# A change to a kernel

A Trainium2 kernel in raw Bass. Each change is traced through the code before it is run; then its result is given, and at the end why.

## The inputs

From the reference program:

~~~python
kernel_name = 'mk_perceiver_d2_seqx_r8_ce5e40'
~~~

The reference program's inputs, by name, type and shape:

~~~text
x: float32 [8, 64, 256]
ctx_2048: float32 [8, 128, 256]
L0_xattn_Wq: float32 [256, 256]
L0_xattn_bq: float32 [256]
L0_xattn_Wkv: float32 [256, 512]
L0_xattn_bkv: float32 [512]
L0_xattn_Wp: float32 [256, 256]
L0_xattn_bp: float32 [256]
L0_attn_Wq: float32 [256, 2048]
L0_attn_Wk: float32 [256, 2048]
L0_attn_Wv: float32 [256, 2048]
L0_attn_Wo: float32 [2048, 256]
L0_attn_lambda_init: float32 [16]
L0_ffn_w_gate: float32 [256, 8]
L0_ffn_w_gate_up: float32 [8, 256, 256]
L0_ffn_w_down: float32 [8, 128, 256]
L0_ffn_w_sh_gate_up: float32 [256, 1024]
L0_ffn_w_sh_down: float32 [512, 256]
L1_xattn_q_w: float32 [256, 2048]
L1_xattn_q_b: float32 [2048]
L1_xattn_k_w: float32 [256, 2048]
L1_xattn_k_b: float32 [2048]
L1_xattn_v_w: float32 [256, 2048]
L1_xattn_v_b: float32 [2048]
L1_xattn_ki_w: float32 [256, 2048]
L1_xattn_ki_b: float32 [2048]
L1_xattn_vi_w: float32 [256, 2048]
L1_xattn_vi_b: float32 [2048]
L1_xattn_o_w: float32 [2048, 256]
L1_xattn_o_b: float32 [256]
L1_xattn_nq_s: float32 [2048]
L1_xattn_nkt_s: float32 [2048]
L1_xattn_nki_s: float32 [2048]
L1_attn_W_latent: float32 [256, 128]
L1_attn_b_latent: float32 [128]
L1_attn_W_d: float32 [256, 2048]
L1_attn_b_d: float32 [2048]
L1_attn_W_proj: float32 [2048, 256]
L1_attn_b_proj: float32 [256]
L1_ffn_Wg: float32 [8, 256]
L1_ffn_w1: float32 [8, 704, 256]
L1_ffn_w3: float32 [8, 704, 256]
L1_ffn_w2: float32 [8, 256, 704]
~~~

## The kernel

This version passes the check below. Parts that the changes do not touch are left out, as marked.

~~~python
from contextlib import ExitStack
import numpy as np
import concourse.bass as bass
from concourse import mybir
ALU = mybir.AluOpType
ACT = mybir.ActivationFunctionType
AX = mybir.AxisListType
F32 = mybir.dt.float32
F32R = mybir.dt.float32r
BF16 = mybir.dt.bfloat16
I16 = mybir.dt.int16
P = 128
D = 256
C2 = D // P
B, T = 8, 64
NT = B * T // P
NTOK = B * T
S = 128
NKT = B
H = 16
HD0 = 16
# ... lines 22 to 27 left out
LN255 = float(np.log(255.0))
RING = 4
SENT = -3.0e38
WA, WB = 768, 512
L0A = (0, 16, 768, 256)
# ... lines 33 to 37 left out
QB, KB, VB, NQ, NK, DB = 0, 16, 32, 48, 64, 80
# ... lines 39 to 50 left out
def build(nc, x_in, ctx_in, w_x0, w_l0a, w_l0f, w_l1p, w_l1x, w_l1a, w_l1f, gates, vecs, rows, ident_in, mask_in, rope_in, rotm_in, wl_in, out):
    with ExitStack() as top:
        def sem(name):
            return top.enter_context(nc.semaphore(name))
        def sb(name, shape, dt=F32, ctx=top):
            return ctx.enter_context(nc.sbuf_tensor(name, shape, dt))
        ps = top.enter_context(nc.psum_tensor("ps", [P, 8, 512], F32))
# ... lines 58 to 67 left out
        ident_bf = sb("ident_bf", [P, P], BF16)
# ... lines 69 to 82 left out
        wb_lo = sb("wb_lo", [P, 2, WB], F32R)
        ctx = sb("ctx", [P, NKT, D])
        soft = sb("soft", [P, 3, 512])
        st, pr = soft[:, 0, :], soft[:, 1:3, :]
        rms = sb("rms", [P, NKT + NT])
        mx = sb("mx", [P, 8])
# ... lines 89 to 94 stand in the diff
        wl = sb("wl", [P, C2, HD])
        wl_hi = sb("wl_hi", [P, C2, HD], F32R)
        wl_lo = sb("wl_lo", [P, C2, HD], F32R)
        loaded = [sem("ctx_loaded"), sem("ident_loaded"), sem("x_loaded"), sem("wkv_loaded"), sem("wqp_loaded"), sem("row_loaded")]
        set_up = sem("set_up")
        passed_pool, passed_pe = sem("passed_pool"), sem("passed_pe")
        ct_t, ct_hi_done, ct_lo_done, wx_split = sem("ct_t"), sem("ct_hi_done"), sem("ct_lo_done"), sem("wx_split")
        consts = sem("consts")
        a_loaded = [sem("a_loaded_0"), sem("a_loaded_1")]
        b_loaded = [sem("b_loaded_0"), sem("b_loaded_1")]
        a_hi, b_hi = sem("a_hi"), sem("b_hi")
        a_split, b_split = sem("a_split"), sem("b_split")
        a_used, b_used = sem("a_used"), sem("b_used")
# ... lines 108 to 114 stand in the diff
        la = {n: sem("la_" + n) for n in ("whi", "wlo", "lt", "lte", "late", "rot", "dve", "kr", "krot", "q", "qe", "s", "se", "sh", "e", "p", "t", "te", "pv", "ohi", "olo")}
        x_ready = sem("x_ready")
        y_done = sem("y_done")
        stored = sem("stored")
        def mm3(o, a, b, start, stop, **kw):
            nc.tensor.matmul(o, a[0], b[0], start=start, stop=False, **kw)
# ... lines 121 to 129 left out
        def apart(eng):
            eng.sem_inc(passed_pool if eng is nc.gpsimd else passed_pe, 1)
        def load_block(sp, n, k, m, src, stage):
            u, a, cols = k % 2, stage[2], stage[2] + stage[3]
            old = not isinstance(n, int) or n >= 2
            if old:
                sp.wait_ge(a_split, n - 1)
                if isinstance(n, int):
                    sp.wait_ge(b_split, n - 1)
            block_of = src[bass.ds(m, 1)].rearrange("a p m -> p (a m)")
            sp.dma_start(raw[:, u, 0:a], block_of[:, 0:a]).then_inc(a_loaded[u], 16)
# ... lines 141 to 150 stand in the diff
        def hi_part(act, part, i, k, stage, stride=2):
            n, u = stride * i + k, k % 2
            old = not isinstance(n, int) or n >= 2
            cols = slice(0, stage[2]) if part == "a" else slice(stage[2], stage[2] + stage[3])
            dst, loaded_, done, used = (wa_hi, a_loaded, a_hi, a_used) if part == "a" else (wb_hi, b_loaded, b_hi, b_used)
            act.wait_ge(loaded_[u], 16 * ((stride // 2) * i + k // 2) + 16)
            if old:
                act.wait_ge(used, n - 1)
            nc.scalar.activation(dst[:, u, 0:cols.stop - cols.start], raw[:, u, cols], ACT.Copy).then_inc(done, 1)
        def lo_part(pool, part, i, k, stage, stride=2):
            n, u = stride * i + k, k % 2
            cols = slice(0, stage[2]) if part == "a" else slice(stage[2], stage[2] + stage[3])
# ... lines 163 to 166 left out
        def next_part(f, eng, i, u, stage, following, lead=1):
            n = 2 * i + u + lead if isinstance(i, int) else 0
            if n < stage[1] or (n == stage[1] and following):
                f(eng, "a", i, stage[0] + u + lead, following if n == stage[1] else stage)
        def peeled(eng, count, step):
            for u in range(2):
                step(0, u)
            with eng.Fori(1, count // 2 - 1) as i:
# ... lines 175 to 178 left out
        def lo_parts(pool, stage, following, lead=1):
            def step(i, u):
                lo_part(pool, "b", i, stage[0] + u, stage)
                next_part(lo_part, pool, i, u, stage, following, lead)
            peeled(pool, stage[1], step)
        LNS = 3
        def ln_dve_stats(dve, n):
# ... lines 186 to 193 left out
            nc.vector.tensor_scalar(vareps[:], mv[:, :, 1], 1e-5, None, ALU.add).then_inc(ln_step, 1)
            dve.wait_ge(ln_pow, n + 1)
            for t in range(NT):
                last = nc.vector.tensor_scalar(xn[:, t, :], x[:, t, :], mv[:, t, 0:1], rstd[:, t:t + 1], ALU.subtract, ALU.mult)
# ... lines 198 to 222 left out
        def ln_act(act, n):
            for j in range(2):
                bank, hi, _ = ln_views(j)
                act.wait_ge(ln_t, 2 * n + j + 1)
                nc.scalar.activation(hi, bank, ACT.Copy).then_inc(ln_hi, 1)
        def twice(off):
            return row[:, off:off + D].unsqueeze(1).broadcast_to([1, 2, D])
        def y_start(off):
            src = twice(off) if off is not None else zero[:, :].broadcast_to([1, 512])
            for k in range(2):
                nc.tensor.matmul(ps[:, 6 + k, :], ones[0:1, :], src, start=True, stop=False, skip_group_check=True)
# ... lines 234 to 239 left out
        def add_y(dve, n, whole):
            for k in range(2):
                dve.wait_ge(*((y_done, n + 1) if k == 0 else whole))
                v = x[:, 2 * k:2 * k + 2, :].rearrange("p t d -> p (t d)")
                nc.vector.tensor_tensor(v, ps[:, 6 + k, :], v, ALU.add).then_inc(x_ready, 1)
            dve.wait_ge(x_ready, 2 * n + 2)
        def flat(ap):
            return ap.rearrange("p a b -> p (a b)")
        mc = ExitStack()
        ct_hi = sb("ct_hi", [P, C2, B * S], F32R, mc)
        ct_lo = sb("ct_lo", [P, C2, B * S], F32R, mc)
        acc = sb("acc", [P, 1536], ctx=mc)
        m0 = ExitStack()
        wx = sb("wx", [P, C2, 1024], ctx=m0)
        wx_hi = sb("wx_hi", [P, C2, 1024], F32R, m0)
        wx_lo = sb("wx_lo", [P, C2, 1024], F32R, m0)
        qf = sb("qf", [P, NT, D], ctx=m0)
        kf = sb("kf", [P, NKT, D], ctx=m0)
        vf = sb("vf", [P, C2, B * S], ctx=m0)
        kres = sb("kres", [P, NKT, D], ctx=m0)
        qs = sb("qs", [P, NT * H], ctx=m0)
        qr = sb("qr", [P, NT * H], ctx=m0)
        ks = sb("ks", [P, NKT * H], ctx=m0)
        kr = sb("kr", [P, NKT * H], ctx=m0)
        vs = sb("vs", [P, C2], ctx=m0)
        vr = sb("vr", [P, C2], ctx=m0)
        q_rep = sb("q_rep", [P, NT, (H + 2) * HW], BF16, m0)
        k_rep = sb("k_rep", [P, NKT, (H + 2) * HW], BF16, m0)
        vti = sb("vti", [P, C2, B * S], BF16, m0)
        vi = sb("vi", [P, NKT, D], BF16, m0)
        qt = sb("qt", [P, 2, NTOK], BF16, m0)
        kt = sb("kt", [P, 2, B * S], BF16, m0)
# ... lines 272 to 279 stand in the diff
        m1 = ExitStack()
        qh = sb("qh", [P, 512], ctx=m1)
        kh = sb("kh", [P, 512], ctx=m1)
        vh = sb("vh", [P, 2, NT, HD], ctx=m1)
        dd = sb("dd", [P, 2, 256], ctx=m1)
        ddt = sb("ddt", [P, 2, P], ctx=m1)
        m1.close()
        m2 = ExitStack()
# ... lines 288 to 298 left out
        m2.close()
        m3 = ExitStack()
        kst = sb("kst", [P, H, B * S], ctx=m3)
        qst = sb("qst", [P, H, NTOK], ctx=m3)
        nqk = sb("nqk", [P, H], ctx=m3)
        m3.close()
        sq = flat(soft[:])
        rq = flat(xn[:, 0:2, :])
        rk = flat(xn[:, 2:4, :]).rearrange("p (g k) -> p g k", g=4)
        m4 = ExitStack()
        qc = sb("qc", [P, B, 2, T], ctx=m4)
        qsn = sb("qsn", [P, B, 2, T], ctx=m4)
# ... lines 311 to 316 left out
        m4.close()
        mc.close()
        mu = ExitStack()
        qn = sb("qn", [P, 2, NTOK], ctx=mu)
        kn = sb("kn", [P, 2, B * S], ctx=mu)
# ... lines 322 to 324 left out
        mu.close()
        def setup_sync(sp):
            sp.dma_start(ctx[:], ctx_in).then_inc(loaded[0], 16)
            sp.dma_start(ident[:], ident_in).then_inc(loaded[1], 16)
            sp.dma_start(wx[:, :, D:3 * D], w_x0[:, :, D:3 * D]).then_inc(loaded[3], 16)
            sp.dma_start(row[:], rows).then_inc(loaded[5], 16)
            sp.dma_start(x[:], x_in).then_inc(loaded[2], 16)
            for k in (0, 3):
                sp.dma_start(wx[:, :, k * D:(k + 1) * D], w_x0[:, :, k * D:(k + 1) * D]).then_inc(loaded[4], 16)
            for dst, src in ((vec, vecs), (mask, mask_in), (rope, rope_in), (gate, gates), (rotm, rotm_in), (wl, wl_in)):
                sp.dma_start(dst[:], src).then_inc(consts, 16)
        CONSTS = 6 * 16
        def clear_idle(eng, buf, signal):
            heads = buf[:, :, 0:H * HW].rearrange("p t (h w) -> p t h w", w=HW)
            eng.memset(heads[:, :, :, 3 * HD0:HW], 0.0).then_inc(signal, 1)
            eng.memset(buf[:, :, H * HW:(H + 2) * HW], 0.0).then_inc(signal, 1)
        def setup_pool(pool):
            nc.gpsimd.memset(ones[:], 1.0).then_inc(set_up, 1)
            nc.gpsimd.memset(zero[:], 0.0).then_inc(set_up, 1)
            nc.gpsimd.memset(neghalf[:], -0.5).then_inc(set_up, 1)
            nc.gpsimd.memset(rnd[:], ROUND).then_inc(set_up, 1)
# ... lines 346 to 353 stand in the diff
            pe.wait_ge(loaded[1], 16)
            for c in range(C2):
                for k in range(NKT):
                    last = nc.tensor.transpose(ps[:, 2 + 2 * c + k // 4, (k % 4) * P:(k % 4 + 1) * P], ctx[:, k, c * P:(c + 1) * P], ident[:])
            last.then_inc(ct_t, 1)
            pe.wait_ge(loaded[5], 16)
# ... lines 360 to 398 left out
        VI_TURN = 1
        def l0x_turn_values(pe):
            pe.wait_ge(x0["vti"], 1)
            for k in range(NKT):
                for c in range(C2):
                    last = nc.tensor.transpose(bank_bf(6 + k // 4)[:, (k % 4) * D + c * P:(k % 4) * D + (c + 1) * P], vti[:, c, k * P:(k + 1) * P], ident_bf[:])
            last.then_inc(x0["vi_t"], 1)
            pe.wait_ge(x0["vi"], 1)
        def l0x_turn(pe, pair, u):
            for t in range(NT):
                nc.tensor.transpose(bank_bf(0)[:, t * P:(t + 1) * P], q_rep[:, t, bass.ds(pair * 2 * HW, P)], ident_bf[:])
# ... lines 410 to 470 stand in the diff
                    last = nc.tensor.transpose(ps[:, 2 + c, t * P:(t + 1) * P], xn[:, t, c * P:(c + 1) * P], ident[:])
            last.then_inc(x0["at_t"], 1)
            y_start(R_BP)
            pe.wait_ge(x0["at_lo"], 1)
            for c in range(C2):
                last = y_add(lambda t: xt(c, t * P, P), (wx_hi[:, c, 3 * D:], wx_lo[:, c, 3 * D:]), c == 1)
            last.then_inc(x0["y"], 1)
        def l0x_pool(pool):
            for k, n in ((2, 1), (0, 2), (3, 3)):
                pool.wait_ge(x0["wx_hi"], n)
                cols = slice(k * D, (k + 1) * D)
                nc.gpsimd.tensor_tensor(wx_lo[:, :, cols], wx[:, :, cols], wx_hi[:, :, cols].bitcast(F32), ALU.subtract).then_inc(wx_split, 1)
            qv = qf[:].rearrange("p t (h e) -> p (t h) e", e=HD0)
            pool.wait_ge(x0["q1"], 1)
# ... lines 485 to 500 stand in the diff
            act.wait_ge(ct_t, 1)
            for c in range(C2):
                last = nc.scalar.activation(ct_hi[:, c, :], flat(ps[:, 2 + 2 * c:4 + 2 * c, :]), ACT.Copy)
            last.then_inc(ct_hi_done, 1)
            act.wait_ge(x0["kb"], 1)
            nc.scalar.activation(kb[:], ps[:, 0, 0:D], ACT.Copy).then_inc(x0["kbe"], 1)
            act.wait_ge(loaded[4], 32)
            for k in (0, 3):
                nc.scalar.activation(wx_hi[:, :, k * D:(k + 1) * D], wx[:, :, k * D:(k + 1) * D], ACT.Copy).then_inc(x0["wx_hi"], 1)
            ln_act(act, 0)
            def values(c):
                act.wait_ge(x0["mm"], (3, 5)[c])
                nc.scalar.activation(vf[:, c, :], flat(ps[:, VBANK[c][0]:VBANK[c][1], :]), ACT.Identity, bias=vec[:, XVB + c:XVB + c + 1]).then_inc(x0["ve"], 1)
            def key_part(r, j, src):
                dst = k_rep[:, 4 * j:4 * j + 4, 0:H * HW].rearrange("p t (h w) -> p t h w", w=HW)[:, :, :, r * HD0:(r + 1) * HD0]
                nc.scalar.activation(dst, src[:, 4 * j:4 * j + 4, :].rearrange("p t (h e) -> p t h e", e=HD0), ACT.Copy).then_inc(x0["k1"] if r == 0 else x0["k2"], 1)
# ... lines 517 to 519 left out
            nc.scalar.activation(flat(qf[:]), flat(ps[:, 0:2, :]), ACT.Copy, scale=0.25).then_inc(x0["qe"], 1)
            for j in range(2):
                act.wait_ge(x0["kd"], j + 1)
                key_part(0, j, kf)
            values(1)
            for j in range(2):
                act.wait_ge(x0["kres"], j + 1)
                key_part(1, j, kres)
# ... lines 528 to 556 stand in the diff
            last.then_inc(x0["at_hi"], 1)
        def l0x_dve(dve):
            c = Count(0)
            step = x0["dve"]
            clear_idle(nc.vector, k_rep, x0["kz"])
            dve.wait_ge(loaded[1], 16)
            nc.vector.tensor_copy(ident_bf[:], ident[:]).then_inc(x0["idbf"], 1)
# ... lines 564 to 566 left out
            for k in range(C2):
                last = nc.vector.tensor_tensor(ct_lo[:, k, :], flat(ps[:, 2 + 2 * k:4 + 2 * k, :]), ct_hi[:, k, :].bitcast(F32), ALU.subtract)
# ... lines 569 to 572 left out
            def amax(src, s):
                nc.vector.tensor_reduce(s, src, AX.X, ALU.max, apply_absolute_value=True).then_inc(step, 1)
                c.up()
            def scale_of(s, r, sem_done):
                dve.wait_ge(step, c.base + c.n)
                nc.vector.tensor_scalar(s, s, 1.0 / 127.0, 1e-8, ALU.mult, ALU.max).then_inc(step, 1)
                dve.wait_ge(step, c.up())
                nc.vector.reciprocal(r, s).then_inc(sem_done, 1)
                if sem_done is step:
                    dve.wait_ge(step, c.up())
            def heads(ap, j):
                return ap[:, 4 * j:4 * j + 4, :].rearrange("p t (h e) -> p (t h) e", e=HD0)
            def per_head(ap, j):
                return ap[:, 4 * H * j:4 * H * (j + 1)].unsqueeze(2).broadcast_to([P, 4 * H, HD0])
            for j in range(2):
                dve.wait_ge(x0["mm"], j + 1)
                dve.wait_ge(x0["kbe"], 1)
                nc.vector.tensor_tensor(kf[:, 4 * j:4 * j + 4, :], ps[:, 2 + 2 * j:4 + 2 * j, :].rearrange("p b (t d) -> p (b t) d", d=D),
                                        kb[:].unsqueeze(1).broadcast_to([P, 4, D]), ALU.add).then_inc(x0["ke"], 1)
# ... lines 592 to 596 left out
            for j in range(2):
                nc.vector.tensor_tensor(heads(kf, j), heads(kf, j), per_head(kr, j), ALU.mult).then_inc(step, 1)
                c.up()
            for j in range(2):
                dve.wait_ge(step, c.n - 1 + j)
                kj = kf[:, 4 * j:4 * j + 4, :].rearrange("p t d -> p (t d)")
                nc.vector.tensor_scalar(kj, kj, ROUND, ROUND, ALU.add, ALU.subtract).then_inc(x0["kint"], 1)
            for j in range(2):
                dve.wait_ge(x0["kint"], j + 1)
                nc.vector.tensor_tensor(heads(kf, j), heads(kf, j), per_head(ks, j), ALU.mult).then_inc(x0["kd"], 1)
            qv = qf[:].rearrange("p t (h e) -> p (t h) e", e=HD0)
            dve.wait_ge(x0["qe"], 1)
            amax(qv, qs[:])
            scale_of(qs[:], qr[:], x0["q1"])
            def key_part(r, j):
                return k_rep[:, 4 * j:4 * j + 4, 0:H * HW].rearrange("p t (h w) -> p t h w", w=HW)[:, :, :, r * HD0:(r + 1) * HD0]
            def by_tile(ap, j):
                return ap[:, 4 * j:4 * j + 4, :].rearrange("p t (h e) -> p t h e", e=HD0)
# ... lines 615 to 619 left out
            for r in range(3):
                for t in range(NT):
                    dst = q_rep[:, t, 0:H * HW].rearrange("p (h w) -> p h w", w=HW)[:, :, r * HD0:(r + 1) * HD0]
                    last = nc.vector.tensor_scalar(dst, qf[:, t, :].rearrange("p (h e) -> p h e", e=HD0), ROUND, ROUND, ALU.add, ALU.subtract)
# ... lines 624 to 631 left out
            for k in range(C2):
                last = nc.vector.tensor_scalar(vf[:, k, :], vf[:, k, :], vr[:, k:k + 1], ROUND, ALU.mult, ALU.add)
            last.then_inc(x0["vr"], 1)
            def turned(pair, u):
                dve.wait_ge(x0["turn"], pair + 1)
                nc.vector.tensor_copy(kt[:, u, :], bank_bf(1)).then_inc(x0["kt"], 1)
            def outputs(pair, u):
                dve.wait_ge(x0["pv"], 8 * pair + 8)
                nc.vector.reciprocal(rs[:], sums[:, u, :]).then_inc(x0["rs"], 1)
                dve.wait_ge(x0["rs"], pair + 1)
                for a in range(2):
# ... lines 643 to 675 stand in the diff
            last.then_inc(x0["at_lo"], 1)
            add_y(dve, 0, (x0["y"], 1))
        N1 = L0A[0]
        def by_batch(ap):
            return ap.rearrange("p (b e k) -> p e b k", e=2, k=T)
        def banks45():
# ... lines 682 to 704 left out
        def l0a_pv(pe, h, u):
# ... lines 706 to 709 left out
            for b in range(B):
# ... lines 711 to 713 left out
            last.then_inc(l0["pv"], 1)
        def l0a_scores(pe, h, u):
# ... lines 716 to 718 left out
            for b in range(B):
# ... lines 720 to 737 left out
        def l0a_pe(pe):
# ... lines 739 to 748 left out
            with pe.Fori(1, H // 2) as i:
# ... lines 750 to 755 left out
        def l0a_pool(pool):
            lo_part(pool, "a", 0, L0A[0], L0A)
            ln_pool(pool, 1)
            lo_part(pool, "a", 0, L0A[0] + 1, L0A)
            lo_parts(pool, L0A, L0F, 2)
        def l0a_act(act):
            hi_part(act, "a", 0, L0A[0], L0A)
            ln_act(act, 1)
            act.wait_ge(l0["lam"], 1)
            nc.scalar.activation(lam[:], ps[:, 3, 0:H], ACT.Exp, scale=-1.0).then_inc(l0["lam"], 1)
            def turned(h):
                act.wait_ge(l0["t"], h + 1)
                nc.scalar.activation(flat(ddt[:]), ps[:, 3, 0:2 * P], ACT.Copy).then_inc(l0["te"], 1)
            def after(h, u):
                act.wait_ge(l0["pv"], h + 1)
                if exists(h, h - 2):
                    act.wait_ge(b_used, h + N1 - 1)
                nc.scalar.activation(by_batch(ot_hi[:, u, 0, :]), banks45(), ACT.Copy).then_inc(l0["ohi"], 1)
            def head(i, u):
# ... lines 775 to 778 left out
                nc.scalar.activation(qh[:], ps[:, 0, :], ACT.Copy).then_inc(l0["qe"], 1)
                act.wait_ge(l0["k"], h + 1)
                nc.scalar.activation(kh[:], ps[:, 1, :], ACT.Copy).then_inc(l0["ke"], 1)
                if exists(h, h - 1):
                    hi_part(act, "b", i, N1 + u - 1, L0A)
                next_part(hi_part, act, i, u, L0A, None)
# ... lines 785 to 787 left out
                nc.scalar.activation(pr[:, u, :], st, ACT.Exp, scale=T ** -0.5).then_inc(l0["e"], 1)
# ... lines 789 to 792 left out
            with act.Fori(1, H // 2 - 1) as i:
# ... lines 794 to 799 left out
            hi_part(act, "b", 0, N1 + H - 1, L0A)
# ... lines 801 to 807 left out
        def l0a_dve(dve):
# ... lines 809 to 811 left out
            for k in range(3):
                if k == 0:
                    nc.vector.tensor_scalar(lam[:], lam[:], 1.0, None, ALU.add).then_inc(l0["dve"], 1)
                elif k == 1:
                    nc.vector.reciprocal(lam[:], lam[:]).then_inc(l0["dve"], 1)
                else:
                    nc.vector.tensor_scalar(lam[:], lam[:], -1.0, None, ALU.mult).then_inc(l0["dve"], 1)
# ... lines 819 to 822 left out
            def head(h, u):
                c = Count(3 + STEPS0 * h)
                dve.wait_ge(a_used, h + N1 + 1)
                if exists(h, h - 2):
                    dve.wait_ge(l0["pv"], h - 1)
                nc.vector.tensor_copy(vh[:, u, :, :].rearrange("p t d -> p (t d)"), ps[:, 2, :]).then_inc(l0["ve"], 1)
                dve.wait_ge(l0["s"], h + 1)
                nc.vector.tensor_tensor(st.rearrange("p (f g k) -> p f g k", f=2, g=4), ps[:, 0:2, 0:256].rearrange("p f (g k) -> p f g k", g=4),
                                        mask[:].unsqueeze(1).unsqueeze(1).broadcast_to([P, 2, 4, T]), ALU.add).then_inc(l0["se"], 1)
                dve.wait_ge(l0["se"], h + 1)
                nc.vector.tensor_reduce(mx[:], groups(st), AX.X, ALU.max).then_inc(l0["dve"], 1)
# ... lines 834 to 836 left out
                nc.vector.tensor_reduce(sm[:], groups(pr[:, u, :]), AX.X, ALU.add).then_inc(l0["dve"], 1)
# ... lines 838 to 840 left out
                nc.vector.tensor_scalar(rc[:, 4:8], rc[:, 4:8], lam[:, bass.ds(h, 1)], None, ALU.mult).then_inc(l0["dve"], 1)
                dve.wait_ge(l0["dve"], c.up())
                nc.vector.tensor_tensor(groups(pr[:, u, :]), groups(pr[:, u, :]), wide(rc[:], 8, T), ALU.mult).then_inc(l0["dve"], 1)
                dve.wait_ge(l0["dve"], c.up())
                assert c.n == STEPS0
                nc.vector.tensor_tensor(dd[:, u, :], pr[:, u, 0:256], pr[:, u, 256:512], ALU.add).then_inc(l0["d"], 1)
# ... lines 847 to 850 left out
            with dve.Fori(1, H // 2) as i:
# ... lines 852 to 861 left out
        def route_act(act, k):
            if k == 0:
                act.wait_ge(consts, CONSTS)
                nc.scalar.activation(gate_hi[:].rearrange("p a b e -> p (a b e)"), gate[:].rearrange("p a b e -> p (a b e)"), ACT.Copy).then_inc(ff["ghi"], 1)
            act.wait_ge(ff["shift"], k + 1)
            nc.scalar.activation(sh[:], sh[:], ACT.Exp).then_inc(ff["e"], 1)
        def route_dve(dve, k):
# ... lines 869 to 888 left out
            nc.vector.tensor_tensor(sel[:], sel[:], sh[:], ALU.mult).then_inc(step, 1)
            dve.wait_ge(step, c.up())
            nc.vector.tensor_reduce(ssum[:], sel[:], AX.X, ALU.add).then_inc(step, 1)
# ... lines 892 to 895 left out
            nc.vector.tensor_tensor(comb[:, 0:8, :].rearrange("p e t -> p t e"), sel[:], wide(ssum[:], NT, 8), ALU.mult).then_inc(ff["comb"], 1)
# ... lines 897 to 904 left out
        def ffn_down(m, u, bank, r0, r1, first, final):
            for t in range(NT):
                o = (h_hi[r0:r1, u, t * P:(t + 1) * P], h_lo[r0:r1, u, t * P:(t + 1) * P])
                last = mm3(ps[:, bank + t // 2, (t % 2) * D:(t % 2 + 1) * D], o, wb(u, 0, D, r0, r1),
                           first and t % 2 == 0, final and t % 2 == 1, skip_group_check=True)
# ... lines 910 to 915 left out
        def ffn_act_hi(act, m, u, nb_used):
            act.wait_ge(ff["h"], m + 1)
            if nb_used is not None:
                act.wait_ge(b_used, nb_used)
            nc.scalar.activation(h_hi[:, u, :], hh[:, u, :], ACT.Copy).then_inc(ff["hhi"], 1)
        def ffn_dve(dve, n, m, u, old):
# ... lines 922 to 925 left out
            nc.vector.tensor_tensor(hh[:, u, :], sg[:, u, :], ps[:, 2 * u + 1, :], ALU.mult).then_inc(ff["h"], 1)
            dve.wait_ge(ff["hhi"], m + 1)
            nc.vector.tensor_tensor(h_lo[:, u, :], hh[:, u, :], h_hi[:, u, :].bitcast(F32), ALU.subtract).then_inc(ff["hlo"], 1)
        def ffn_add(dve, bank, expert, used, xstep):
            dve.wait_ge(b_used, used)
            for t in range(NT):
                last = nc.vector.scalar_tensor_tensor(x[:, t, :], ps[:, bank + t // 2, (t % 2) * D:(t % 2 + 1) * D],
                                                      comb[:, bass.ds(expert, 1), t], x[:, t, :], ALU.mult, ALU.add)
# ... lines 934 to 936 left out
        def l0f_pe(pe):
# ... lines 938 to 953 left out
            with pe.Fori(1, CH0 // 2) as i:
# ... lines 955 to 1007 left out
        def proj_keys(act, m):
# ... lines 1009 to 1011 left out
            nc.scalar.activation(sq[:, 0:1024], kst[:, bass.ds(m, 1), :].rearrange("p a n -> p (a n)"), ACT.Square).then_inc(l1["sqk"], 1)
        def proj_act(act, i, u):
# ... lines 1014 to 1019 left out
            nc.scalar.activation(sq[:, 1024:1536], ps[:, 4 + u, :], ACT.Square, bias=vec[:, bass.ds(m + QB, 1)]).then_inc(l1["sqq"], 1)
            if exists(m, m - 1):
                proj_keys(act, m - 1)
        def proj_acc(dve, m):
            dve.wait_ge(l1["sqk"], m + 1)
            nc.vector.tensor_tensor(acc[:, 0:1024], acc[:, 0:1024], sq[:, 0:1024], ALU.add).then_inc(l1["acck"], 1)
            dve.wait_ge(l1["acck"], m + 1)
        def proj_dve(dve, m, u):
            dve.wait_ge(l1["sqq"], m + 1)
            nc.vector.tensor_scalar(qst[:, bass.ds(m, 1), :].rearrange("p a n -> p (a n)"), ps[:, 4 + u, :], vec[:, bass.ds(m + QB, 1)], nqk[:, bass.ds(m, 1)],
                                    ALU.add, ALU.mult).then_inc(l1["qst"], 1)
# ... lines 1031 to 1033 left out
            nc.vector.tensor_scalar(kst[:, bass.ds(m, 1), :].rearrange("p a n -> p (a n)"), flat(ps[:, 2 * u:2 * u + 2, :]), vec[:, bass.ds(m + KB, 1)], None, ALU.add).then_inc(l1["kst"], 1)
# ... lines 1035 to 1069 left out
        def out_x(pe, h, u):
            pe.wait_ge(l1["olo"], h + 1)
            pe.wait_ge(b_split, h + NX + 1)
            y_add(lambda t: (ot_hi[:, u, 0, t * P:(t + 1) * P], ot_lo[:, u, 0, t * P:(t + 1) * P]), wb(u, 0, D), h is H - 1).then_inc(b_used, 1)
        def within(m):
            return not isinstance(m, int) or 0 <= m < H
        def l1x_pe(pe):
# ... lines 1077 to 1095 left out
            def turn(m, u):
# ... lines 1097 to 1121 left out
        def l1x_pool(pool):
# ... lines 1123 to 1125 left out
            nc.gpsimd.tensor_tensor(nqk[:], vec[:, NQ:NQ + H], vec[:, NK:NK + H], ALU.mult).then_inc(l1["nqk"], 1)
            def proj(i, u):
# ... lines 1128 to 1131 left out
                nc.gpsimd.tensor_tensor(acc[:, 1024:1536], acc[:, 1024:1536], sq[:, 1024:1536], ALU.add).then_inc(l1["accq"], 1)
# ... lines 1133 to 1140 left out
            nc.gpsimd.tensor_tensor(rms[:], rms[:], neghalf[:, 0:1].broadcast_to([P, NKT + NT]), ALU.pow).then_inc(l1["var"], 1)
            pool.wait_ge(l1["rk"], 1)
            def head(m, u):
                if exists(m, m - 2):
                    pool.wait_ge(l1["s"], m - 1)
                nc.gpsimd.tensor_tensor(qn[:, u, :], qst[:, bass.ds(m, 1), :].rearrange("p a n -> p (a n)"), rq, ALU.mult).then_inc(l1["qn"], 1)
            def turn(i, u):
# ... lines 1148 to 1159 left out
        def l1x_act(act):
# ... lines 1161 to 1169 left out
            nc.scalar.activation(rq, ps[:, 4, :], ACT.Copy).then_inc(l1["rk"], 1)
            def exps(m, u):
# ... lines 1172 to 1174 left out
                nc.scalar.activation(pr[:, u, :], st, ACT.Exp, scale=HD ** -0.5).then_inc(l1["e"], 1)
            def turned(h):
                act.wait_ge(l1["t"], h + 1)
                nc.scalar.activation(flat(ptx[:]), ps[:, 2, :], ACT.Copy).then_inc(l1["te"], 1)
            def mixed(h):
# ... lines 1180 to 1182 left out
                nc.scalar.activation(flat(u_hi[:]), flat(ps[:, 3:5, :]), ACT.Copy).then_inc(l1["uhi"], 1)
            def outs(h, u):
# ... lines 1185 to 1187 left out
                nc.scalar.activation(ot_hi[:, u, 0, :], ps[:, 5, :], ACT.Identity, bias=vec[:, bass.ds(h + VB, 1)]).then_inc(l1["ohi"], 1)
            def keys(m, u):
                if exists(m, m - 2):
                    act.wait_ge(l1["s"], m - 1)
                nc.scalar.activation(kn[:, u, :], kst[:, bass.ds(m, 1), :].rearrange("p a n -> p (a n)"), ACT.Copy).then_inc(l1["kn"], 1)
            def turn(i, k):
# ... lines 1194 to 1212 left out
            for u in range(5):
                turn(H // 2 - 1, u)
        STEPS1 = 3
        def l1x_dve(dve):
# ... lines 1217 to 1221 left out
            with dve.Fori(1, H // 2) as i:
# ... lines 1223 to 1226 left out
            nc.vector.tensor_scalar(rms[:], ps[:, 2, 0:NKT + NT], 1.0 / (H * HD), 1e-6, ALU.mult, ALU.add).then_inc(l1["var"], 1)
            dve.wait_ge(l1["var"], 2)
            nc.vector.tensor_tensor(acc[:].rearrange("p (t n) -> p t n", n=P), ident[:].unsqueeze(1).broadcast_to([P, NKT + NT, P]),
                                    rms[:].unsqueeze(2).broadcast_to([P, NKT + NT, P]), ALU.mult).then_inc(l1["diag"], 1)
# ... lines 1231 to 1236 left out
            def scores(m, u):
                c = Count(STEPS1 * m)
                dve.wait_ge(l1["s"], m + 1)
                nc.vector.tensor_tensor(st, ps[:, u, :], rk.rearrange("p g k -> p (g k)"), ALU.mult).then_inc(l1["se"], 1)
                dve.wait_ge(l1["se"], m + 1)
                nc.vector.tensor_reduce(mx[:, 0:4], groups(st, 4), AX.X, ALU.max).then_inc(l1["dve"], 1)
                dve.wait_ge(l1["dve"], c.up())
                nc.vector.tensor_tensor(groups(st, 4), groups(st, 4), wide(mx[:, 0:4], 4, S), ALU.subtract).then_inc(l1["sh"], 1)
            def weights(m, u):
                c = Count(STEPS1 * m + 1)
                dve.wait_ge(l1["e"], m + 1)
                nc.vector.tensor_reduce(sm[:, 0:4], groups(pr[:, u, :], 4), AX.X, ALU.add).then_inc(l1["dve"], 1)
# ... lines 1249 to 1251 left out
                nc.vector.tensor_tensor(groups(pr[:, u, :], 4), groups(pr[:, u, :], 4), wide(rc[:, 0:4], 4, S), ALU.mult).then_inc(l1["p"], 1)
            def mixed(h):
                dve.wait_ge(l1["uhi"], h + 1)
                nc.vector.tensor_tensor(flat(u_lo[:]), flat(ps[:, 3:5, :]), flat(u_hi[:]).bitcast(F32), ALU.subtract).then_inc(l1["ulo"], 1)
            def outs(h, u):
                dve.wait_ge(l1["ohi"], h + 1)
                nc.vector.scalar_tensor_tensor(ot_lo[:, u, 0, :], ps[:, 5, :], vec[:, bass.ds(h + VB, 1)], ot_hi[:, u, 0, :].bitcast(F32), ALU.add, ALU.subtract).then_inc(l1["olo"], 1)
            def turn(m, u):
# ... lines 1260 to 1267 left out
            for m in range(4):
                turn(m, m % 2)
            with dve.Fori(2, H // 2) as i:
                for u in range(2):
                    turn(2 * i + u, u)
            for m in range(H, H + 3):
                turn(m, m % 2)
# ... lines 1275 to 1284 left out
        def l1a_scores(pe, j):
# ... lines 1286 to 1289 left out
            for b in range(B):
# ... lines 1291 to 1301 left out
        def l1a_pv(pe, j, u):
# ... lines 1303 to 1306 left out
            for b in range(B):
                k0 = T * (b % 2)
                last = nc.tensor.matmul(ps[:, 4 + b % 2, (b // 2) * P:(b // 2 + 1) * P], lat[k0:k0 + T, b // 2, :], dtl[k0:k0 + T, b // 2, :], start=True, stop=True)
            last.then_inc(la["pv"], 1)
# ... lines 1311 to 1328 left out
        def l1a_pe(pe):
# ... lines 1330 to 1349 left out
            with pe.Fori(1, H // 4) as i:
# ... lines 1351 to 1364 left out
        def l1a_act(act):
            ln_act(act, 4)
            nc.scalar.activation(flat(wl_hi[:]), flat(wl[:]), ACT.Copy).then_inc(la["whi"], 1)
            act.wait_ge(la["lt"], 1)
            nc.scalar.activation(lt[:], ps[:, 0, :], ACT.Identity, bias=vec[:, LB:LB + 1]).then_inc(la["lte"], 1)
            act.wait_ge(la["lt"], 2)
            nc.scalar.activation(lat[:].rearrange("p t d -> p (t d)"), ps[:, 1, :], ACT.Copy).then_inc(la["late"], 1)
            def after(j, u):
                act.wait_ge(la["t"], j + 1)
                nc.scalar.activation(flat(dtl[:]), ps[:, 2, :], ACT.Copy).then_inc(la["te"], 1)
                act.wait_ge(la["pv"], j + 1)
                if exists(j, j - 2):
                    act.wait_ge(b_used, j + NA - 1)
                for a in range(2):
                    last = nc.scalar.activation(by_batch(ot_hi[:, u, a, :]), banks45f(a), ACT.Copy)
                last.then_inc(la["ohi"], 1)
            def step(i, u):
# ... lines 1382 to 1388 left out
                nc.scalar.activation(pr[:, u, :], st, ACT.Exp, scale=HD ** -0.5).then_inc(la["e"], 1)
# ... lines 1390 to 1393 left out
        def l1a_dve(dve):
            ln_dve(dve, 4)
            dve.wait_ge(la["whi"], 1)
            nc.vector.tensor_tensor(flat(wl_lo[:]), flat(wl[:]), flat(wl_hi[:]).bitcast(F32), ALU.subtract).then_inc(la["wlo"], 1)
            rc_, rs_ = (rope[:, k, :].unsqueeze(1).broadcast_to([P, B, T]) for k in range(2))
# ... lines 1399 to 1401 left out
            nc.vector.tensor_tensor(by(lcos[:]), by(lt[:]), rc_, ALU.mult).then_inc(la["dve"], 1)
            dve.wait_ge(la["rot"], 1)
            nc.vector.tensor_tensor(by(lsin[:]), by(ps[:, 2, :]), rs_, ALU.mult).then_inc(la["dve"], 1)
# ... lines 1405 to 1408 left out
            def queries(j):
                if exists(j, j - 1):
                    dve.wait_ge(la["s"], j)
                for a in range(2):
                    dve.wait_ge(la["q"] if a == 0 else a_used, j + 1 if a == 0 else j + NA + 1)
                    bias = vec[:, bass.ds(2 * j + (DB + a), 1)]
                    nc.vector.scalar_tensor_tensor(qc[:, :, a, :], by(ps[:, a, :]), bias, rc_, ALU.add, ALU.mult)
                    last = nc.vector.scalar_tensor_tensor(qsn[:, :, a, :], by(ps[:, a, :]), bias, rs_, ALU.add, ALU.mult)
# ... lines 1417 to 1423 left out
            def step(j, u):
# ... lines 1425 to 1429 left out
                nc.vector.tensor_tensor(groups(st), groups(ps[:, 3, :]), mask[:].unsqueeze(1).broadcast_to([P, 8, T]), ALU.add).then_inc(la["se"], 1)
                dve.wait_ge(la["se"], j + 1)
                nc.vector.tensor_reduce(mx[:], groups(st), AX.X, ALU.max).then_inc(la["dve"], 1)
# ... lines 1433 to 1435 left out
                nc.vector.tensor_reduce(sm[:], groups(pr[:, u, :]), AX.X, ALU.add).then_inc(la["dve"], 1)
# ... lines 1437 to 1440 left out
                nc.vector.tensor_tensor(groups(pr[:, u, :]), groups(pr[:, u, :]), wide(rc[:], 8, T), ALU.mult).then_inc(la["p"], 1)
            for u in range(2):
                step(u, u)
            with dve.Fori(1, H // 4) as i:
# ... lines 1445 to 1455 left out
        def l1f_pe(pe):
# ... lines 1457 to 1459 left out
            def down(i, k):
                m, u, pair = 2 * CH1 * i + CH0 + k, k % 2, k // CH1
                pe.wait_ge(ff["hlo"], m + 1)
                pe.wait_ge(b_split, m + (NF - CH0) + 1)
                for e, r0, r1, first, final in experts_of(k % CH1):
                    if first:
                        pe.wait_ge(ff["ev"], 4 * i + 2 * pair + e + (CH0 - 1))
                    last = ffn_down(m, u, 4 + 2 * e, r0, r1, first, final)
                last.then_inc(b_used, 1)
            with pe.Fori(0, 2) as i:
# ... lines 1470 to 1475 left out
        def l1f_pool(pool):
            ln_pool(pool, 5)
            with pool.Fori(0, 2) as i:
# ... lines 1479 to 1484 left out
        def l1f_act(act):
            ln_act(act, 5)
            route_act(act, 1)
            with act.Fori(0, 2) as i:
# ... lines 1489 to 1497 left out
        def l1f_dve(dve):
# ... lines 1499 to 1501 left out
            with dve.Fori(0, 2) as i:
# ... lines 1503 to 1505 left out
                    if (k - 1) % CH1 == CH1 // 2 or (k and k % CH1 == 0):
                        e = 2 * (k // CH1) if k % CH1 else 2 * (k // CH1) - 1
                        ffn_add(dve, 4 + 2 * (e % 2), 4 * i + e, m + (NF - CH0), 4 * i + e + (CH0 + 1))
                ffn_add(dve, 6, 4 * i + 3, 2 * CH1 * i + 2 * CH1 + NF, 4 * i + 3 + (CH0 + 1))
        block = top.enter_context(nc.Block())
        @block.sync
# ... lines 1512 to 1518 stand in the diff
        @block.gpsimd
        def _(pool):
# ... lines 1521 to 1526 stand in the diff
            l1a_pool(pool)
            l1f_pool(pool)
        @block.scalar
        def _(act):
            l0x_act(act)
# ... lines 1532 to 1552 left out
def kernel(**inputs):
# ... lines 1554 to 1609 left out
    return r.results[0]["x_out"].reshape(B, T, D)
~~~

## The check

Each version is built for the chip and then run in the instruction-level simulator with its race detector on. The run must end, and the outputs must be finite and agree with the reference within bounds. A version can fail by a data race, a semaphore race, a deadlock, NaN or inf, wrong values, a read of memory that it has not written, or a refusal by the build. The simulator fills memory that was never written with NaN and refuses most reads of bytes that still belong to an earlier tile.

## Change 1, to the kernel above

~~~diff
--- before.py
+++ after.py
@@ -89,6 +89,9 @@
         sm = sb("sm", [P, 8])
         rc = sb("rc", [P, 8])
         lam = sb("lam", [P, H])
+        mo = ExitStack()
+        pti = sb("pti", [P, RING, B * S], I16, mo)
+        mo.close()
         ot_hi = sb("ot_hi", [P, 2, 2, 512], F32R)
         ot_lo = sb("ot_lo", [P, 2, 2, 512], F32R)
         rotm = sb("rotm", [P, P])
@@ -108,7 +111,8 @@
         ln_step, ln_pow, ln_xn, ln_t, ln_hi, ln_lo = (sem(n) for n in ("ln_step", "ln_pow", "ln_xn", "ln_t", "ln_hi", "ln_lo"))
         x0 = {n: sem("x0_" + n) for n in (
             "wx_hi", "kz", "kb", "kbe", "wk_lo", "mm", "qe", "ke", "ve", "dve", "q1", "q2", "vr", "qrep", "kint", "kd", "k1", "kres", "k2", "krep", "idbf", "vti", "vi_t", "vi",
-            "turn", "qt", "kt", "s", "nm", "nb", "e", "t", "pt_dve", "pt_act", "pv", "rs", "out", "y", "at_t", "at_hi", "at_lo")}
+            "turn", "qt", "kt", "s", "nm", "nb", "e", "pt", "pv", "rs", "out", "y", "at_t", "at_hi", "at_lo")}
+        turned_in = [sem("x0_turned_in_%d" % r) for r in range(RING)]
         l0 = {n: sem("l0_" + n) for n in ("lam", "q", "k", "qe", "ke", "ve", "s", "se", "dve", "sh", "e", "d", "t", "te", "pv", "ohi", "olo")}
         ff = {n: sem("ff_" + n) for n in ("lg", "dve", "shift", "e", "comb", "ghi", "glo", "g", "sg", "h", "hhi", "hlo", "ev")}
         l1 = {n: sem("l1_" + n) for n in ("acc0", "nqk", "sqq", "kst", "qst", "sqk", "acck", "accq", "ms", "var", "rk", "diag", "placed", "qn", "kn", "s", "se", "dve", "sh", "e", "p", "t", "te", "u", "uhi", "ulo", "ohi", "olo")}
@@ -141,10 +145,11 @@
             if old:
                 sp.wait_ge(b_split, n - 1)
             sp.dma_start(raw[:, u, a:cols], block_of[:, a:cols]).then_inc(b_loaded[u], 16)
-        def load_stage(sp, src, stage):
+        def load_first(sp, src, stage):
+            for u in range(2):
+                load_block(sp, stage[0] + u, u, u, src, stage)
+        def load_rest(sp, src, stage):
             first, count = stage[0], stage[1]
-            for u in range(2):
-                load_block(sp, first + u, u, u, src, stage)
             with sp.Fori(1, count // 2) as i:
                 for u in range(2):
                     load_block(sp, 2 * i + (first + u), u, 2 * i + u, src, stage)
@@ -272,8 +277,8 @@
         ei = flat(kres[:]).bitcast(I16).rearrange("p (r n) -> p r n", r=RING)
         pt = flat(vf[:]).bitcast(BF16).rearrange("p (r n) -> p r n", r=RING)
         kb = sb("kb", [P, D], ctx=m0)
-        nm = sb("nm", [P, 2], ctx=m0)
-        nb = sb("nb", [P, 2], ctx=m0)
+        nm = sb("nm", [P, 3], ctx=m0)
+        nb = sb("nb", [P, 3], ctx=m0)
         sums = sb("sums", [P, 2, 8], ctx=m0)
         rs = sb("rs", [P, 8], ctx=m0)
         m0.close()
@@ -346,8 +351,6 @@
             clear_idle(nc.gpsimd, q_rep, set_up)
         def bank_bf(b):
             return ps[:, b, :].bitcast(BF16)
-        def bank_i16(b):
-            return ps[:, b, :].bitcast(I16)
         VBANK = ((6, 8), (2, 4))
         def l0x_pe_before(pe):
             pe.wait_ge(loaded[0], 16)
@@ -410,61 +413,42 @@
             for t in range(NKT):
                 last = nc.tensor.transpose(bank_bf(1)[:, t * P:(t + 1) * P], k_rep[:, t, bass.ds(pair * 2 * HW, P)], ident_bf[:])
             last.then_inc(x0["turn"], 1)
-        TL, VL, TURN, OUT = 2, 4, 2, 3
-        EV_ACT = tuple(r for r in range(16) if r % 2 == 0)
-        def shared(i, m, mine, sem_mine, sem_other):
-            q, r = divmod(m, 16)
-            if r in mine:
-                return sem_mine, (i + q) * len(mine) + len([a for a in mine if a <= r])
-            return sem_other, (i + q) * (16 - len(mine)) + len([a for a in range(r + 1) if a not in mine])
-        def copied(i, m):
-            return shared(i, m, EV_ACT, x0["pt_act"], x0["pt_dve"])
+        UNITS, VL, TURN, OUT = NT * H, 5, 2, 4
+        def slot(m):
+            return flat(ps[:, 2 + 2 * (m % 3):4 + 2 * (m % 3), :])
         def exists(i, n):
             return not isinstance(i, int) or n >= 0
-        def l0x_pe_unit(pe, i, m, live=True):
-            n, k, a, t = 16 * i + m, m % 8, (m % 8) // 4, m % 4
-            pair, u = 2 * i + m // 8, (m // 8) % 2
-            if live:
+        def l0x_pe_unit(pe, n):
+            k, a, t, pair, u = n % 8, (n % 8) // 4, n % 4, n // 8, (n // 8) % 2
+            if n < UNITS:
                 if k == 0:
                     pe.wait_ge(x0["qt"], pair + 1)
                     pe.wait_ge(x0["kt"], pair + 1)
-                if exists(i, n - 2):
-                    pe.wait_ge(x0["e"], n - 1)
+                if n >= 3:
+                    pe.wait_ge(x0["e"], n - 2)
                 for j in range(2):
-                    last = nc.tensor.matmul(ps[:, 2 + 2 * (m % 2) + j, :], qt[64 * a:64 * a + 48, u, t * P:(t + 1) * P],
+                    last = nc.tensor.matmul(slot(n)[:, j * 512:(j + 1) * 512], qt[64 * a:64 * a + 48, u, t * P:(t + 1) * P],
                                             kt[64 * a:64 * a + 48, u, j * 512:(j + 1) * 512], start=True, stop=True)
                 last.then_inc(x0["s"], 1)
-            if exists(i, n - TL) and (live or m < TL):
-                pe.wait_ge(x0["e"], n - TL + 1)
-                if exists(i, n - TL - 2):
-                    pe.wait_ge(*copied(i, m - TL - 2))
+            if n >= VL:
+                q, kp = divmod(n - VL, 8)
+                if kp == 0 and q > 0:
+                    pe.wait_ge(x0["out"], q)
+                if k == TURN + 1 and pair + 2 <= H // 2:
+                    pe.wait_ge(x0["qt"], pair + 2)
+                pe.wait_ge(x0["pt"], n - VL + 1)
                 for kk in range(NKT):
-                    last = nc.tensor.transpose(bank_bf(6 + (m - TL) % 2)[:, kk * P:(kk + 1) * P], ei[:, (m - TL) % RING, kk * P:(kk + 1) * P].bitcast(BF16), ident_bf[:])
-                last.then_inc(x0["t"], 1)
-            if exists(i, n - VL):
-                q, kp = divmod(m - VL, 8)
-                if kp == 0 and exists(i, n - VL - 1):
-                    pe.wait_ge(x0["out"], 2 * i + q)
-                if live and k == TURN + 1:
-                    pe.wait_ge(x0["qt"], pair + 2)
-                pe.wait_ge(*copied(i, m - VL))
-                for kk in range(NKT):
-                    last = nc.tensor.matmul(ps[:, 0, 256 + 16 * kp:272 + 16 * kp], pt[:, (m - VL) % RING, kk * P:(kk + 1) * P],
-                                            vi[:, kk, bass.ds((2 * i + q) * 32 + (kp // 4) * HD0, HD0)], start=kk == 0, stop=kk == NKT - 1)
+                    last = nc.tensor.matmul(ps[:, 0, 256 + 16 * kp:272 + 16 * kp], pt[:, (n - VL) % RING, kk * P:(kk + 1) * P],
+                                            vi[:, kk, q * 32 + (kp // 4) * HD0:q * 32 + (kp // 4) * HD0 + HD0], start=kk == 0, stop=kk == NKT - 1)
                 last.then_inc(x0["pv"], 1)
-            if live and k == TURN:
+            if k == TURN and pair + 1 < H // 2:
                 l0x_turn(pe, pair + 1, 1 - u)
         def l0x_pe(pe):
             l0x_pe_before(pe)
-            for m in range(16):
-                l0x_pe_unit(pe, 0, m)
-                if m == VI_TURN:
+            for n in range(UNITS + VL):
+                l0x_pe_unit(pe, n)
+                if n == VI_TURN:
                     l0x_turn_values(pe)
-            with pe.Fori(1, 4) as i:
-                for m in range(16):
-                    l0x_pe_unit(pe, i, m)
-            for m in range(VL):
-                l0x_pe_unit(pe, 4, m, live=False)
             pe.wait_ge(x0["out"], 8)
             for c in range(C2):
                 for t in range(NT):
@@ -485,16 +469,23 @@
             nc.gpsimd.tensor_tensor(qv, qv, qr[:].unsqueeze(2).broadcast_to([P, NT * H, HD0]), ALU.mult).then_inc(x0["q2"], 1)
             pool.wait_ge(x0["vr"], 1)
             nc.gpsimd.tensor_tensor(flat(vti[:]), flat(vf[:]), rnd[:, :].broadcast_to([P, C2 * B * S]), ALU.subtract).then_inc(x0["vti"], 1)
-        def l0x_copy_pt(eng, i, m):
-            n = 16 * i + m
-            act = m % 16 in EV_ACT
-            eng.wait_ge(x0["t"], n + 1)
-            if exists(i, n - RING):
-                eng.wait_ge(x0["pv"], n - RING + 1)
-            if act:
-                nc.scalar.activation(pt[:, m % RING, :], bank_i16(6 + m % 2), ACT.Copy).then_inc(x0["pt_act"], 1)
-            else:
-                nc.vector.tensor_copy(pt[:, m % RING, :], bank_i16(6 + m % 2)).then_inc(x0["pt_dve"], 1)
+        def l0x_pool_units(pool):
+            def unit(n):
+                r = n % RING
+                pool.wait_ge(turned_in[r], (n // RING + 1) * 16)
+                if n >= RING:
+                    pool.wait_ge(x0["pv"], n - RING + 1)
+                nc.gpsimd.tensor_copy(pt[:, r, :], pti[:, r, :]).then_inc(x0["pt"], 1)
+            pool.wait_ge(x0["vti"], 1)
+            for n in range(UNITS):
+                unit(n)
+        def l0x_sync(sp):
+            for n in range(UNITS):
+                r = n % RING
+                sp.wait_ge(x0["e"], n + 1)
+                if n >= RING:
+                    sp.wait_ge(x0["pt"], n - RING + 1)
+                sp.dma_start_transpose(pti[:, r, :].rearrange("p (k q) -> p k q", q=P), ei[:, r, :]).then_inc(turned_in[r], 16)
         def l0x_act(act):
             act.wait_ge(loaded[3], 16)
             nc.scalar.activation(wx_hi[:, :, D:3 * D], wx[:, :, D:3 * D], ACT.Copy).then_inc(x0["wx_hi"], 1)
@@ -528,29 +519,21 @@
             def turned(pair, u):
                 act.wait_ge(x0["turn"], pair + 1)
                 nc.scalar.activation(qt[:, u, :], bank_bf(0)[:, 0:NTOK], ACT.Copy).then_inc(x0["qt"], 1)
-            def unit(i, m, live=True):
-                n, k, pair, u = 16 * i + m, m % 8, 2 * i + m // 8, (m // 8) % 2
-                if live:
-                    act.wait_ge(x0["nb"], n + 1)
-                    if exists(i, n - RING):
-                        act.wait_ge(x0["t"], n - RING + 1)
-                    if k == 0 and exists(i, n - 16):
-                        act.wait_ge(x0["out"], pair - 1)
-                    col = (m % 4) * H + (m % 8) // 4
-                    nc.scalar.activation(ei[:, m % RING, :], flat(ps[:, 2 + 2 * (m % 2):4 + 2 * (m % 2), :]), ACT.Exp, bias=nb[:, m % 2:m % 2 + 1],
-                                         scale=qs[:, bass.ds(2 * pair + col, 1)], accum_out=sums[:, u, k:k + 1]).then_inc(x0["e"], 1)
-                if live and k == TURN:
+            def unit(n):
+                k, pair, u = n % 8, n // 8, (n // 8) % 2
+                act.wait_ge(x0["nb"], n + 1)
+                if n >= RING:
+                    act.wait_ge(turned_in[n % RING], (n // RING) * 16)
+                if k == 0 and n >= 16:
+                    act.wait_ge(x0["out"], pair - 1)
+                col = 2 * pair + (n % 4) * H + k // 4
+                nc.scalar.activation(ei[:, n % RING, :], slot(n), ACT.Exp, bias=nb[:, n % 3:n % 3 + 1],
+                                     scale=qs[:, col:col + 1], accum_out=sums[:, u, k:k + 1]).then_inc(x0["e"], 1)
+                if k == TURN and pair + 1 < H // 2:
                     turned(pair + 1, 1 - u)
-                if (m - TL) % 16 in EV_ACT and exists(i, n - TL) and (live or m < TL):
-                    l0x_copy_pt(act, i, m - TL)
             turned(0, 0)
-            for m in range(16):
-                unit(0, m)
-            with act.Fori(1, 4) as i:
-                for m in range(16):
-                    unit(i, m)
-            for m in range(TL):
-                unit(4, m, live=False)
+            for n in range(UNITS):
+                unit(n)
             act.wait_ge(x0["at_t"], 1)
             for c in range(C2):
                 last = nc.scalar.activation(xt_hi[:, c, :], ps[:, 2 + c, :], ACT.Copy, scale=vs[:, c:c + 1])
@@ -643,33 +626,26 @@
                     last = nc.vector.tensor_tensor(xn[:, :, bass.ds(32 * pair + HD0 * a, HD0)], ps[:, 0, 256 + 64 * a:320 + 64 * a].rearrange("p (t e) -> p t e", t=NT),
                                                    rs[:, 4 * a:4 * a + 4].unsqueeze(2).broadcast_to([P, NT, HD0]), ALU.mult)
                 last.then_inc(x0["out"], 1)
-            def unit(i, m, live=True):
-                n, k, pair, u = 16 * i + m, m % 8, 2 * i + m // 8, (m // 8) % 2
-                if live:
+            def unit(n):
+                k, pair, u = n % 8, n // 8, (n // 8) % 2
+                if n < UNITS:
                     dve.wait_ge(x0["s"], n + 1)
-                    nc.vector.tensor_reduce(nm[:, m % 2:m % 2 + 1], flat(ps[:, 2 + 2 * (m % 2):4 + 2 * (m % 2), :]), AX.X, ALU.max, negate=True).then_inc(x0["nm"], 1)
+                    nc.vector.tensor_reduce(nm[:, n % 3:n % 3 + 1], slot(n), AX.X, ALU.max, negate=True).then_inc(x0["nm"], 1)
                     dve.wait_ge(x0["nm"], n + 1)
-                    if exists(i, n - 2):
-                        dve.wait_ge(x0["e"], n - 1)
-                    col = (m % 4) * H + (m % 8) // 4
-                    nc.vector.tensor_scalar(nb[:, m % 2:m % 2 + 1], nm[:, m % 2:m % 2 + 1], qs[:, bass.ds(2 * pair + col, 1)], LN255, ALU.mult, ALU.add).then_inc(x0["nb"], 1)
-                if k == OUT and exists(i, n - 8):
+                    if n >= 3:
+                        dve.wait_ge(x0["e"], n - 2)
+                    col = 2 * pair + (n % 4) * H + k // 4
+                    nc.vector.tensor_scalar(nb[:, n % 3:n % 3 + 1], nm[:, n % 3:n % 3 + 1], qs[:, col:col + 1], LN255, ALU.mult, ALU.add).then_inc(x0["nb"], 1)
+                if k == OUT and pair > 0:
                     outputs(pair - 1, 1 - u)
-                if (m - TL) % 16 not in EV_ACT and exists(i, n - TL) and (live or m < TL):
-                    l0x_copy_pt(dve, i, m - TL)
-                if live and k == TURN:
+                if k == TURN and pair + 1 < H // 2:
                     turned(pair + 1, 1 - u)
             turned(0, 0)
-            for m in range(16):
-                unit(0, m)
-                if m == VI_TURN:
+            for n in range(UNITS + OUT + 1):
+                unit(n)
+                if n == VI_TURN:
                     dve.wait_ge(x0["vi_t"], 1)
                     nc.vector.tensor_copy(vi[:].rearrange("p k d -> p (k d)"), flat(ps[:, 6:8, :]).bitcast(BF16)).then_inc(x0["vi"], 1)
-            with dve.Fori(1, 4) as i:
-                for m in range(16):
-                    unit(i, m)
-            for m in range(OUT + 1):
-                unit(4, m, live=False)
             dve.wait_ge(x0["at_hi"], 1)
             for k in range(C2):
                 last = nc.vector.scalar_tensor_tensor(xt_lo[:, k, :], ps[:, 2 + k, :], vs[:, k:k + 1], xt_hi[:, k, :].bitcast(F32), ALU.mult, ALU.subtract)
@@ -1512,7 +1488,10 @@
         def _(sp):
             setup_sync(sp)
             for src, stage in zip((w_l0a, w_l0f, w_l1p, w_l1x, w_l1a, w_l1f)[:6], (L0A, L0F, L1P, L1X, L1A, L1F)):
-                load_stage(sp, src, stage)
+                load_first(sp, src, stage)
+                if stage is L0A:
+                    l0x_sync(sp)
+                load_rest(sp, src, stage)
             sp.wait_ge(ff["ev"], CH0 + E1)
             sp.dma_start(out, x[:]).then_inc(stored, 16)
             sp.wait_ge(stored, 16)
@@ -1521,6 +1500,7 @@
             setup_pool(pool)
             ln_pool(pool, 0)
             l0x_pool(pool)
+            l0x_pool_units(pool)
             l0a_pool(pool)
             l0f_pool(pool)
             l1x_pool(pool)
~~~

### Trace

1. Hunks in order.
   - `pti` is added, 4×1024 int16, in a stack `mo` that closes at once, just before `ot_hi`.
   - `t`, `pt_dve` and `pt_act` become `pt`; four semaphores `turned_in` are added.
   - `load_stage` is split into `load_first` and `load_rest`.
   - `nm` and `nb` grow to 3 columns. `bank_i16` goes.
   - PE units: three score slots (banks 2-3, 4-5, 6-7), no PE transposes of `ei`, `VL` 4→5, `OUT` 3→4, all 64 units unrolled.
   - Pool casts `pti` to `pt`; SP issues DMA transposes from `ei` to `pti`.
   - The ACT and DVE units lose their copies.
   - The SP and Pool programs call the new parts.

2. Does `pti` share bytes with something live? It takes 4·1024·2 = 8192 bytes per partition. `ot_hi` takes 2·2·512·4 = 8192, so the overlay covers `ot_hi` only and `rotm`, loaded at setup, is not reached. The first printed write of `ot_hi` is in `l0a_act`, behind `l0["pv"]`, and in ACT order after `act.wait_ge(x0["at_t"], 1)`. PE gives `at_t` after `out` 8, hence after `pv` 64, hence after Pool's last read of `pti`. Closed.

3. Is the transpose legal? `ei` and `pti` are 2-byte SBUF, 128 partitions, issued on SP. The Trainium skill page on DMA asks for HWDGE, an SBUF destination, 2-byte elements and a multiple of 16 partitions. It warns of two transposing streams; only SP transposes in the printed lines. The output view `p (k q)` puts key block k at columns 128k, as the old PE transposes did. Pool's `tensor_copy` reads int16 and writes bf16 in SBUF, with no PSUM operand; values up to 255 are exact in bf16.

4. The rings, at n = 0, 4, 63.
   - `ei[n % 4]`: exp 4 waits `turned_in[0]` ≥ 16; exp 63 waits `turned_in[3]` ≥ 240, which is 15 transposes. Each semaphore has one DMA in flight, since SP waits for `pt` ≥ n-3 before reuse.
   - `pti`: SP at n=4 waits `pt` ≥ 1.
   - `pt`: Pool at n=4 waits `pv` ≥ 1.
   - `pt` lies in `vf`; Pool waits `x0["vti"]` before its first write, so the read of `vf` has ended.
   
   Every consumer names the right count.

5. Score slots. Unit 3 reuses banks 2-3 after `e` ≥ 1; exp 0 is behind `nb`, hence behind the DVE reduction. `nb[n % 3]` is rewritten at n=3 after `e` ≥ 1. Unit 2 is the first to use banks 6-7, where `l0x_turn_values` put its transposes after unit 1; that helper ends with `pe.wait_ge(x0["vi"], 1)`, so the DVE copy is over. Columns: pair 7, t=3, a=1 gives 14+48+1 = 63 of 64.

6. Bank 0 is shared: `l0x_turn` writes its first 1024 bytes, ACT's `turned` reads them into `qt`, PV writes columns 256 up, and DVE's `outputs` reads those. What keeps PV off the bank while ACT reads? The line is `if k == TURN + 1 and pair + 2 <= H // 2: pe.wait_ge(x0["qt"], pair + 2)`, and it stands inside `if n >= VL`.
   - Middle trip, pair 1: the turn is at the end of n=10, n=11 has k=3 and waits `qt` ≥ 3 before its PV. Closed there.
   - First trip, pair 0: the turn for pair 1 is at the end of n=2. At n=3, 3 ≥ 5 is false, so the wait is skipped. n=4 has no PV and no such wait. At n=5, k is 5, so that condition is false. The next wait for `qt` ≥ 2 is at n=8, `k == 0`.

7. Does something else order the first PV (n=5, unit 0, columns 256-271) after ACT's read for pair 1?
   - The scores of n=5 wait `e` ≥ 3, given by exp 2. In ACT's `unit(2)` the exp comes first and `turned(pair + 1, 1 - u)` comes after, so `e` = 3 precedes the read.
   - `pt` ≥ 1 needs `turned_in[0]` ≥ 16, which needs `e` ≥ 1; this is earlier still.
   - `kp == 0 and q > 0` is false with q=0, so no wait on `out`.
   - `x0["vi"]` was met before the turn was issued.
   
   No path runs from the end of the copy to `qt` back to this matmul. At n=6 `e` ≥ 4 comes from exp 3, after the copy in ACT order, so the gap is the one unit.

8. Was that gap closed before? With `VL` 4 the `qt` wait was also skipped at n=3. But PV of unit 0 at n=4 waited `copied(0, 0)`, that is `pt_act` ≥ 1, and ACT issued that copy in unit 2 after `turned(1, 1)`. The deleted ACT copy carried the order. Pool's `pt` does not.

9. Can the accesses meet in time? Unit 2's scores come only after the `vti`, `vi_t`, `vi` exchange, so exp 2 can end well after exp 0 and the first transpose and cast may be done by then. On `e` = 3, ACT goes on to read 512 bf16 columns from bank 0, while PE runs two 512-column matmuls and then the PV. By the page's figures both take roughly half a microsecond, so an overlap is quite possible. The PSUM page says TensorE writing and ScalarE reading one bank and quadrant collide even at disjoint columns; order must be by bank.

10. Remaining places. DVE's `outputs(q-1)` at n=8q+4 waits `pv` 8q; PE's PV at n=8q+5 waits `out` q, so those are ordered, and the turn at 8q+10 follows them. Bank 1 is reused after `kt`, waited at k=0. The final `outputs(7, 1)` falls at n=68, inside the 69 trips; PE also runs to 68, giving `pv` 64. SP: the first two L0A blocks load before `l0x_sync`, and the rest are needed only later. No cycle: PE at n needs `pt` n-4, which needs exp n-5 and older `pv`.

11. Weighing: rings, counts, overlay and operands hold. The one fault is at n=5: a PE write to bank 0 with nothing ordering it after ACT's read of the same bank for `qt` of pair 1. The columns are disjoint, so values would survive if the bank rule were not applied; with the race detector on, a PSUM bank conflict is the expected first failure.

Verdict before the run: it fails with a data race (chance of passing: 20 in 100).

### Result

The version failed with a data race.

~~~text
PsumBankConflict: PSUM bank conflict (core 0): PE WRITE(ps) and the earlier Activation READ(ps) both use PSUM bank 0, partitions 0-31, and nothing orders them: the earlier instruction is Activation instruction #20 and engine PE is only synchronized with Activation instructions through #19.
Prior Instruction I-1181 : ACT Activation wait:S[x0_turn]>=2 out=[dt.bfloat16@qt_set+512:[[1024, 128], [1, 512]]] in=[dt.bfloat16@ps_set:[[8192, 128], [1, 512]], 0, 1, 0] func=ActivationFunctionType.Copy  update:S[x0_qt]++1
Current Instruction I-4396 :  PE Matmult wait:S[x0_pt]>=1 out=[dt.float32@ps_set+256:[[4096, 128], [1, 16]]] in=[dt.bfloat16@vi_set:[[2048, 128], [1, 16]], dt.bfloat16@vf_set:[[4096, 128], [1, 128]]] start_tensor_calc=True stop_tensor_calc=False tile_size=(128, 128) tile_position=(0, 0) 
~~~

## Trying a fix

Steps 6 and 7 found this. I-1181, Activation #20, copies bank 0 to `qt` for pair 1. I-4396 is the first PV at n=5, whose `x0["pt"]` ≥ 1 leaves PE synchronized only through Activation #19. PE needs `x0["qt"]` ≥ 2 first.

~~~diff
--- before.py
+++ after.py
@@ -431,10 +431,10 @@
                                             kt[64 * a:64 * a + 48, u, j * 512:(j + 1) * 512], start=True, stop=True)
                 last.then_inc(x0["s"], 1)
+            if k == TURN + 1 and pair + 2 <= H // 2:
+                pe.wait_ge(x0["qt"], pair + 2)
             if n >= VL:
                 q, kp = divmod(n - VL, 8)
                 if kp == 0 and q > 0:
                     pe.wait_ge(x0["out"], q)
-                if k == TURN + 1 and pair + 2 <= H // 2:
-                    pe.wait_ge(x0["qt"], pair + 2)
                 pe.wait_ge(x0["pt"], n - VL + 1)
                 for kk in range(NKT):
~~~

At n=3 PE now waits `qt` ≥ 2 before any PV, so the n=5 write follows the Activation read. No deadlock arises: the turn is issued at n=2, and the copy follows exp 2, which needs no later PE work. The last such wait is `qt` ≥ 8 at n=51, and pair 7 asks for none. The remaining risk is a fault hidden behind the first, in the DMA transpose layout or the left-out lines; the printed rings and bank reuses count out. Chance of passing: 85 in 100.

The patched version passed the check.

The patched version passed the check; it was not run on a chip. The patch cures the fault and keeps the whole change. It gives up some overlap: the scores of n=4 and n=5, held only by `e` >= 2 and `e` >= 3 before, now also wait for ACT's copy. What brings PE as far as Activation #19, exp 2, is the wait for `e` >= 3 at n=5; `pt` >= 1 needs only exp 0 and carries PE no further.

## Why change 1 failed

The rule comes from the Trainium skill's PSUM page: TensorE writing and ScalarE reading one bank and quadrant collide even at disjoint columns, and the read mostly comes back spoiled, so a chip run that overlaps them would be harmed (not run). Before the change, ACT's own program order protected these lines, because its copy to `pt` came after its copy to `qt`; the nested wait never did for pair 1.

The trace in hindsight. The forecast before the first run was right. Steps 6 and 7 decided it, and both hold; step 8 rightly found the order lost with the deleted copy. The timing in step 9 is an estimate, and the check did not need it. The overlay in step 2 rests on how the stack reuses space. The patched version passed, so the check found no fault in the rings, slots and transposes of steps 2 to 5 and 10; that settles nothing about the chip.

To carry over. When a copy moves to another engine, list what its semaphore also ordered by that engine's program order, and run the first trips by hand to see whether a wait nested under a pipeline guard such as `if n >= VL` is skipped while a PSUM bank is shared.
